# A change to a kernel

A Trainium2 kernel in raw Bass. Each change is traced through the code before it is run; then its result is given, and at the end why.

## The inputs

From the reference program:

~~~python
kernel_name = 'mk_dlrm_tower_d1_rec_r8_a5f686'
~~~

The reference program's inputs, by name, type and shape:

~~~text
dense_ctx: float32 [512, 16]
ids: int32 [512, 64]
tbl_0: float32 [125000, 16]
tbl_1: float32 [1250, 16]
tbl_2: float32 [12500, 16]
tbl_3: float32 [1000, 16]
tbl_4: float32 [125000, 16]
tbl_5: float32 [1250, 16]
tbl_6: float32 [1000, 16]
tbl_7: float32 [125000, 16]
tbl_8: float32 [12500, 16]
tbl_9: float32 [125000, 16]
tbl_10: float32 [1000, 16]
tbl_11: float32 [12500, 16]
tbl_12: float32 [125000, 16]
tbl_13: float32 [1000, 16]
tbl_14: float32 [1000, 16]
tbl_15: float32 [12500, 16]
tbl_16: float32 [1000, 16]
tbl_17: float32 [125000, 16]
tbl_18: float32 [1250, 16]
tbl_19: float32 [1000, 16]
tbl_20: float32 [125000, 16]
tbl_21: float32 [125000, 16]
tbl_22: float32 [1000, 16]
tbl_23: float32 [1250, 16]
tbl_24: float32 [12500, 16]
tbl_25: float32 [125000, 16]
tbl_26: float32 [1000, 16]
tbl_27: float32 [125000, 16]
tbl_28: float32 [1000, 16]
tbl_29: float32 [125000, 16]
tbl_30: float32 [1250, 16]
tbl_31: float32 [1250, 16]
tbl_32: float32 [1250, 16]
tbl_33: float32 [125000, 16]
tbl_34: float32 [125000, 16]
tbl_35: float32 [125000, 16]
tbl_36: float32 [1000, 16]
tbl_37: float32 [12500, 16]
tbl_38: float32 [12500, 16]
tbl_39: float32 [12500, 16]
tbl_40: float32 [12500, 16]
tbl_41: float32 [1250, 16]
tbl_42: float32 [1250, 16]
tbl_43: float32 [1250, 16]
tbl_44: float32 [1000, 16]
tbl_45: float32 [1250, 16]
tbl_46: float32 [1000, 16]
tbl_47: float32 [1000, 16]
tbl_48: float32 [12500, 16]
tbl_49: float32 [1000, 16]
tbl_50: float32 [1250, 16]
tbl_51: float32 [1000, 16]
tbl_52: float32 [1000, 16]
tbl_53: float32 [1000, 16]
tbl_54: float32 [1250, 16]
tbl_55: float32 [1000, 16]
tbl_56: float32 [12500, 16]
tbl_57: float32 [1250, 16]
tbl_58: float32 [1000, 16]
tbl_59: float32 [12500, 16]
tbl_60: float32 [1250, 16]
tbl_61: float32 [1250, 16]
tbl_62: float32 [12500, 16]
tbl_63: float32 [12500, 16]
W_top1: float32 [400, 512]
b_top1: float32 [512]
W_top2: float32 [512, 256]
b_top2: float32 [256]
W_top3: float32 [256, 1]
L0_rec_W0: float32 [128, 4096]
L0_rec_b0: float32 [128]
L0_rec_W1: float32 [128, 8192]
L0_rec_b1: float32 [128]
L0_rec_W2: float32 [128, 8192]
L0_rec_b2: float32 [128]
~~~

## The kernel

This version passes the check below. Parts that the changes do not touch are left out, as marked.

~~~python
from contextlib import ExitStack
import concourse.bass as bass
from concourse import mybir
ALU = mybir.AluOpType
ACT = mybir.ActivationFunctionType
AX = mybir.AxisListType
F32 = mybir.dt.float32
I32 = mybir.dt.int32
U32 = mybir.dt.uint32
FR = mybir.dt.float32r
P = 128
BATCH, FIELDS, EMBED, MAPS = 512, 64, 16, 128
HID1, HID2 = 512, 256
BB = P
NBB = BATCH // BB
COLS = 512
CB = COLS // EMBED
PER = BB // CB
NCB = BATCH // CB
HT, FT = 16, 8
NI0, NI1, NJ = FIELDS // HT, MAPS // HT, FIELDS // FT
GROUP = 4
RING = 3
X1_RING = 4
W2_PIECE, W2_RING = 4, 4
NP = FIELDS // W2_PIECE
NCH = COLS // P
X0_DMAS = NJ + NI0
GF = P // CB
NGA = FIELDS // GF
HALF = P // 2
PAIR = "pair"
L1_GROUPS = [[(0, 0), (0, 2), (0, 4), (0, 6)], [(0, 3), (0, 5), (0, 7), (3, 6)],
             [(1, 2), (1, 4), (1, 6), (2, 7)], [(1, 5), (1, 7), (2, 4), (2, 6)],
             [(PAIR, 0), (PAIR, 2)]]
L1_SPLIT = [2, 1, 2, 1, 0]
L1_PRODUCTS = [[(0, 0, 0, 2, 4)], [(0, 0, 3, 2, 3), (3, 3, 6, 1, 1)], [(0, 1, 2, 2, 3), (3, 2, 7, 1, 1)],
               [(0, 1, 5, 2, 2), (2, 2, 4, 2, 2)], []]
L2_GROUPS = [[[(i, j + n) for n in range(GROUP)] for i in range(s * NI1 // 2, (s + 1) * NI1 // 2)
              for j in range(0, NJ, GROUP)] for s in range(2)]
L2_SPLIT = [2, 1, 2, 2] * (NI1 // 4)
QF = FIELDS // 4
START_GROUPS = [[(0, 0)], [(0, 2), (0, 3), (1, 2), (PAIR, 0)], [(0, 5), (1, 4), (1, 5), (2, 4)],
                [(0, 7), (0, 4), (0, 6)], [(3, 6)], [(1, 6), (2, 7)], [(2, 6)], [(1, 7), (PAIR, 2)]]
START_SPLIT = [0, 0, 0, 2, 1, 2, 1, 0]
START_QUARTER = [0, 1, 2, 3, 3, 3, 3, 3]
START_PRODUCTS = [[(0, 0, 0, 1, 1)], [(0, 0, 2, 1, 2), (2, 1, 2, 1, 1)], [(0, 0, 5, 1, 1), (1, 1, 4, 1, 2), (3, 2, 4, 1, 1)],
                  [(0, 0, 7, 1, 1), (1, 0, 4, 2, 2)], [(0, 3, 6, 1, 1)], [(0, 1, 6, 1, 1), (1, 2, 7, 1, 1)],
                  [(0, 2, 6, 1, 1)], [(0, 1, 7, 1, 1)]]
QG = NGA // 4
FIRST, LAYER1, SECOND, START = range(4)
GROUPS = {FIRST: L2_GROUPS[0], LAYER1: L1_GROUPS, SECOND: L2_GROUPS[1], START: START_GROUPS}
SPLIT = {FIRST: L2_SPLIT, LAYER1: L1_SPLIT, SECOND: L2_SPLIT, START: START_SPLIT}
PRODUCTS = {LAYER1: L1_PRODUCTS, START: START_PRODUCTS}
PARTS = 4
NA, NB = len(L2_GROUPS[0]), len(L1_GROUPS)
NG = 2 * NA + NB
SB = sum(n > 0 for n in L1_SPLIT)
NS = 2 * NA + SB
assert NG * PER % RING == 0 and NI1 == 2 * X1_RING and SB % 2 == 0 and NA % 2 == 0 and NP % W2_RING == 0
assert all(len(tiles) >= n <= PARTS // 2 for place in GROUPS for tiles, n in zip(GROUPS[place], SPLIT[place]))
def tiles_of(groups, split, whole):
    return [tile for group, n in zip(groups, split) for tile in (group[:len(group) - n] if whole else group[len(group) - n:])]
L1_WHOLE, L1_PARTS = (tiles_of(L1_GROUPS, L1_SPLIT, whole) for whole in (True, False))
L2_WHOLE, L2_PARTS = (tiles_of(L2_GROUPS[0] + L2_GROUPS[1], L2_SPLIT * 2, whole) for whole in (True, False))
NPARTS = len(L1_PARTS) + len(L2_PARTS)
STEP = [(FIRST, x) for x in range(NA)] + [(LAYER1, x) for x in range(NB)] + [(SECOND, x) for x in range(NA)]
LAST_STEP = [(place, x) for place, x in STEP if place != LAYER1]
START_G = len(START_GROUPS)
START_S = sum(n > 0 for n in START_SPLIT)
def groups_before(c):
    return NG * c + START_G
def splits_before(c):
    return NS * c + START_S
def x2_use(c):
    return NCB * 2 - 1 if isinstance(c, int) and c == NCB - 1 else 2 * c + 2
def x0_use(c):
    return 0 if isinstance(c, int) and c == 0 else 2 * c - 1
def repeat_each(rows, n):
    (step, r), (cs, cols) = rows.ap
    return bass.AP(rows.tensor, rows.offset, [[step, r], [0, n], [cs, cols]])
def repeat_set(rows, n):
    (step, r), (cs, cols) = rows.ap
    return bass.AP(rows.tensor, rows.offset, [[0, n], [step, r], [cs, cols]])
def dlrm_tower(nc, ins, out):
    with ExitStack() as ctx:
        def sb(name, shape, dt=F32):
            return ctx.enter_context(nc.sbuf_tensor(name, shape, dt))
        def ps(name, shape):
            return ctx.enter_context(nc.psum_tensor(name, shape, F32))
        def sem(name):
            return ctx.enter_context(nc.semaphore(name))
        w0 = sb("w0", [P, len(L1_WHOLE), P])
        w1 = sb("w1", [P, len(L2_WHOLE), P])
        w_high = sb("w_high", [P, NPARTS, P], FR)
        w_low = sb("w_low", [P, NPARTS, P], FR)
        w2 = sb("w2", [P, W2_RING, W2_PIECE, P])
# ... lines 98 to 104 left out
        table_rows = sb("table_rows", [P, NCB, NGA], I32)
        first_row = sb("first_row", [P, NGA], I32)
        emb = sb("emb", [P, 2, NGA, EMBED])
        x0 = sb("x0", [FIELDS, COLS])
        x0f = sb("x0f", [P, 2, NJ, COLS])
        x0h = sb("x0h", [P, NI0, COLS])
        x1 = sb("x1", [P, COLS])
        x1h = sb("x1h", [P, X1_RING, COLS])
        prod = sb("prod", [P, RING, GROUP, COLS])
# ... lines 114 to 118 left out
        gram = sb("gram", [P, FIELDS, BB])
        sums = sb("sums", [P, 3, BATCH])
        staged = gram[:, :, :].rearrange("p f b -> p (f b)")
        parts_raw = staged[:, 0:NPARTS * P].rearrange("p (n o) -> p n o", o=P)
        n_second = len(L1_WHOLE) + len(L1_PARTS) - 2
        w0_second = staged[:, NPARTS * P:(NPARTS + n_second) * P].rearrange("p (n o) -> p n o", o=P)
        wt1 = x0f[:, 1, 0:4, :]
        wt2 = x0f[:, 1, 4:6, :].rearrange("p a n -> p (a n)").rearrange("p (k n) -> p k n", n=HID2)
        dense = x0f[0:EMBED, 1, 6, :]
        hid1 = x0f[:, 0, 0:4, :]
        hid2 = x0f[:, 0, 4:6, :]
        y = x0f[:, 0, 6, :]
        x0_dram = nc.dram_tensor("x0_dram", (NCB, FIELDS, COLS), F32, kind="Internal").ap()
        l1_ps = ps("l1_ps", [P, COLS])
        l2_ps = ps("l2_ps", [P, 2, COLS])
        t_ps = ps("t_ps", [P, COLS])
        g_ps = ps("g_ps", [P, 4, COLS])
# ... lines 136 to 139 left out
        gathered = [sem(f"gathered{r}") for r in range(2)]
        gathered0 = [sem(f"gathered0_{v}") for v in range(4)]
        bank_filled, bank_copied = sem("bank_filled"), sem("bank_copied")
        x0_stored, x0_in, x0_rows_in = sem("x0_stored"), sem("x0_in"), sem("x0_rows_in")
        x1h_in = [sem(f"x1h_in{r}") for r in range(X1_RING)]
        prod_ready, prod_used = sem("prod_ready"), sem("prod_used")
        high_ready, low_ready, split_used = sem("high_ready"), sem("low_ready"), sem("split_used")
        x1_ready, x2_ready = sem("x1_ready"), sem("x2_ready")
        sum1_done, sum2_done = sem("sum1_done"), sem("sum2_done")
        sum3_done = sem("sum3_done")
        gram_ps_done, gram_copied = sem("gram_ps_done"), sem("gram_copied")
        w2_in = [sem(f"w2_in{r}") for r in range(W2_RING)]
        w2_used = sem("w2_used")
        mlp_ps_done, mlp_ready = sem("mlp_ps_done"), sem("mlp_ready")
        out_written = sem("out_written")
        def walk(eng, step):
            for k in range(2):
                step(0, k, k)
            with eng.Fori(0, NBB - 1) as t:
                for k in range(2, PER + 2):
                    step(t, k, t * PER + k)
            for k in range(2, PER):
                step(NBB - 1, k, PER * (NBB - 1) + k)
        def layer3_pieces(k, c, place, x):
            if isinstance(c, int):
                return ()
            if k == PER and place == SECOND and x >= NA - 2:
                return (x - NA + 2,)
            if k == PER + 1 and place == FIRST:
                return (x + 2,)
            if k == PER + 1 and place == LAYER1:
                return (NA + 2 + x,) if x < NB - 1 else range(NA + 1 + NB, NP)
            return ()
        def is_last(c):
            return isinstance(c, int) and c == NCB - 1
        def groups(k, c):
            split = 0
            for n, (place, x) in enumerate(LAST_STEP if is_last(c) else STEP):
                yield n, place, x, (START_G + NG * k + n) % RING, split
                split += SPLIT[place][x] > 0
        def part_slots(place, x):
            at = PARTS // 2 * (sum(n > 0 for n in SPLIT[place][:x]) % 2)
            return slice(at, at + SPLIT[place][x])
        block = ctx.enter_context(nc.Block())
        @block.gpsimd
        def _(pool):
            def lookup(c, b, g, done):
                nc.gpsimd.indirect_dma_start(
                    out=emb[:, b, g, :], out_offset=None, in_=ins["table"],
                    in_offset=bass.IndirectOffsetOnAxis(ap=table_rows[:, c, g:g + 1].bitcast(U32), axis=0)).then_inc(done, 16)
            pool.wait_ge(rows_ready, 1)
            for c in range(NCB):
                if c >= 2:
                    pool.wait_ge(x0_stored, 16 * (c + 2))
                for g in range(NGA):
                    lookup(c, c % 2, g, gathered[c % 2] if c else gathered0[g // QG])
        @block.sync
        def _(sp):
            sp.dma_start(table_rows[:, :, :], ins["ids"]).then_inc(ids_in, 16)
            sp.dma_start(first_row[:, :], ins["first_row"]).then_inc(ids_in, 16)
            sp.dma_start(ident[:, :], ins["ident"]).then_inc(ident_in, 16)
            sp.dma_start(w0[:, :, :], ins["w0_first"][:, 0:len(L1_WHOLE), :]).then_inc(w0_in, 16)
            sp.dma_start(parts_raw[:, 0:len(L1_PARTS), :], ins["w0_first"][:, len(L1_WHOLE):, :]).then_inc(w0_in, 16)
            sp.dma_start(w0_second, ins["w0_second"]).then_inc(w0_in, 16)
            sp.dma_start(cin_bias[:, :], ins["cin_bias"]).then_inc(bias_in, 16)
            def store_x0(c, b, g, n):
                sp.dma_start(x0_dram[c, GF * g:GF * (g + n), :].rearrange("(g l) (b d) -> l b g d", l=GF, d=EMBED),
                             emb[:, b, g:g + n, :]).then_inc(x0_stored, 16)
            def load_x0h(c, i):
                sp.dma_start(x0h[:, i, :], repeat_each(x0_dram[c, HT * i:HT * (i + 1), :], FT)).then_inc(x0_in, 16)
            def load_x0f(c, b, j):
                sp.dma_start(x0f[:, b, j, :], repeat_set(x0_dram[c, FT * j:FT * (j + 1), :], HT)).then_inc(x0_in, 16)
            def load_x1(i):
                sp.dma_start(x1h[:, i % X1_RING, :],
                             repeat_each(x1[HT * i:HT * (i + 1), :], FT)).then_inc(x1h_in[i % X1_RING], 16)
            def load_w2(n):
                sp.dma_start(w2[:, n % W2_RING, :, :],
                             ins["w2"][:, n * W2_PIECE:(n + 1) * W2_PIECE, :]).then_inc(w2_in[n % W2_RING], 16)
            def refill_w2(t, first, end):
                for n in range(first, end):
                    sp.wait_ge(w2_used, t * NP + n + 1)
                    load_w2((n + W2_RING) % NP)
            for v in range(4):
                sp.wait_ge(gathered0[v], 16 * QG)
                store_x0(0, 0, QG * v, QG)
                if v:
                    sp.wait_ge(x0_in, 16 * 3 * v)
                sp.wait_ge(x0_stored, 16 * (v + 1))
                load_x0h(0, v)
                load_x0f(0, 0, 2 * v)
                load_x0f(0, 0, 2 * v + 1)
            sp.dma_start(x0[:, :], x0_dram[0]).then_inc(x0_rows_in, 16)
            sp.dma_start(pair_mask[:, :], ins["pair_mask"]).then_inc(mask_in, 16)
            sp.dma_start(parts_raw[:, len(L1_PARTS):, :], ins["w1_parts"]).then_inc(parts_in, 16)
            sp.dma_start(w1[:, :, :], ins["w1_whole"]).then_inc(w1_in, 16)
            sp.wait_ge(gathered[1], 16 * NGA)
            store_x0(1, 1, 0, NGA)
            for n in range(W2_RING):
                load_w2(n)
            sp.wait_ge(x1_ready, 1)
            for i in range(X1_RING):
                load_x1(i)
            def step(t, k, c):
                has_layer3 = k == PER + 1
                if not is_last(c):
                    if k == 0:
                        sp.wait_ge(prod_ready, START_G)
                    sp.wait_ge(x0_stored, 16 * (c + 5))
                    for i in range(NI0):
                        load_x0h(c + 1, i)
                    for j in range(NJ):
                        load_x0f(c + 1, (k + 1) % 2, j)
                    sp.wait_ge(bank_filled, x0_use(c) + 1)
                    sp.dma_start(x0[:, :], x0_dram[c + 1]).then_inc(x0_rows_in, 16)
                for i in range(X1_RING):
                    sp.wait_ge(prod_ready, groups_before(c) + 2 * i + 2)
                    load_x1(X1_RING + i)
                    if has_layer3:
                        refill_w2(t, 2 * i, 2 * i + 2)
                if has_layer3:
                    refill_w2(t, 2 * X1_RING, NP)
                if is_last(c):
                    return
                if not isinstance(c, int) or c < NCB - 2:
                    sp.wait_ge(gathered[k % 2], 16 * NGA * (PER // 2 * t + (k + 2 + k % 2) // 2))
                    store_x0(c + 2, k % 2, 0, NGA)
                sp.wait_ge(sum1_done, c + 2)
                load_x1(0)
                load_x1(1)
                for i in range(2, X1_RING):
                    sp.wait_ge(prod_ready, groups_before(c) + NA + NB + 2 * i + 2)
                    load_x1(i)
            walk(sp, step)
            sp.wait_ge(prod_ready, groups_before(NCB) - NB)
            sp.dma_start(wt1[:, 0:3, :], ins["wt1"][0:3 * P, :].rearrange("(k p) n -> p k n", p=P)).then_inc(mlp_in, 16)
            sp.dma_start(wt1[0:EMBED, 3, :], ins["wt1"][3 * P:3 * P + EMBED, :]).then_inc(mlp_in, 16)
            sp.dma_start(wt2, ins["wt2"].rearrange("(k p) n -> p k n", p=P)).then_inc(mlp_in, 16)
            sp.dma_start(dense, ins["dense"]).then_inc(mlp_in, 16)
            sp.dma_start(wt3[:, :], ins["wt3"]).then_inc(mlp_in, 16)
            sp.dma_start(bt1[:, :], ins["bt1"]).then_inc(mlp_in, 16)
            sp.dma_start(bt2[:, :], ins["bt2"]).then_inc(mlp_in, 16)
            refill_w2(NBB - 1, 0, NP - W2_RING)
            sp.wait_ge(mlp_ready, 7)
            sp.dma_start(out.rearrange("b a -> a b"), y[0:1, :]).then_inc(out_written, 16)
            sp.wait_ge(out_written, 16)
        @block.vector
        def _(dve):
            dve.wait_ge(ids_in, 32)
            nc.vector.tensor_tensor(table_rows[:, :, :], table_rows[:, :, :], first_row[:, :].unsqueeze(1).to_broadcast([P, NCB, NGA]),
                                    ALU.add).then_inc(rows_ready, 1)
            dve.wait_ge(w0_in, 16 * 3)
            n = 0
            for home, tiles in ((w0, L1_WHOLE), (parts_raw, L1_PARTS)):
                for at, (i, j) in enumerate(tiles):
                    if i == PAIR:
                        continue
                    rows = slice(HALF if j == 2 * i else 0, P)
                    nc.vector.tensor_tensor(home[rows, at, :], home[rows, at, :], w0_second[rows, n, :],
                                            ALU.add).then_inc(w0_folded, 1)
                    n += 1
            def weights_low(layer2):
                a, b = (len(L1_PARTS), NPARTS) if layer2 else (0, len(L1_PARTS))
                dve.wait_ge(w_high_ready, 1 + layer2)
                nc.vector.tensor_tensor(w_low[:, a:b, :], parts_raw[:, a:b, :], w_high[:, a:b, :].bitcast(F32),
                                        ALU.subtract).then_inc(w_low_ready, 1)
            def product(place, x, g, lows, buf, b):
                if not (isinstance(g, int) and g < RING):
                    dve.wait_ge(prod_used, g - (RING - 1))
                if not (isinstance(lows, int) and lows == 0):
                    dve.wait_ge(low_ready, lows)
                if place in PRODUCTS:
                    parts = [(prod[:, buf, s:s + n, :], x0h[:, i, :].unsqueeze(1).to_broadcast([P, n, COLS]),
                              x0f[:, b, j:j + (n - 1) * step + 1:step, :]) for s, i, j, step, n in PRODUCTS[place][x]]
                    for s, (kind, i) in enumerate(GROUPS[place][x]):
                        if kind == PAIR:
                            for rows, e in ((slice(HALF, P), i), (slice(0, HALF), i + 1)):
                                parts.append((prod[rows, buf, s, :], x0h[HALF:P, e, :], x0f[HALF:P, b, 2 * e + 1, :]))
                else:
                    i, j = GROUPS[place][x][0]
                    parts = [(prod[:, buf, :, :], x1h[:, i % X1_RING, :].unsqueeze(1).to_broadcast([P, GROUP, COLS]),
                              x0f[:, b, j:j + GROUP, :])]
                for to, left, right in parts:
                    made = nc.vector.tensor_tensor(to, left, right, ALU.mult)
                made.then_inc(prod_ready, 1)
            def low_part(place, x, split, buf):
                count = SPLIT[place][x]
                slots = part_slots(place, x)
                dve.wait_ge(high_ready, split + 1)
                nc.vector.tensor_tensor(low[:, slots, :], prod[:, buf, len(GROUPS[place][x]) - count:len(GROUPS[place][x]), :],
                                        high[:, slots, :].bitcast(F32), ALU.subtract).then_inc(low_ready, 1)
            def sum_dims(x, layer, c, done):
                nc.vector.tensor_reduce(sums[:, layer, bass.ds(c * CB, CB)],
                                        x[:, :].rearrange("p (b d) -> p b d", d=EMBED), AX.X, ALU.add).then_inc(done, 1)
            split = 0
            for x in range(START_G):
                if START_QUARTER.index(START_QUARTER[x]) == x:
                    dve.wait_ge(x0_in, 16 * 3 * (START_QUARTER[x] + 1))
                if START_QUARTER[x] == 3 and START_QUARTER[x - 1] < 3:
                    weights_low(0)
                product(START, x, x, sum(n > 0 for n in START_SPLIT[:max(x - RING + 1, 0)]), x % RING, 0)
                if x and START_SPLIT[x - 1]:
                    low_part(START, x - 1, split, (x - 1) % RING)
                    split += 1
            weights_low(1)
            dve.wait_ge(x1_ready, 1)
            sum_dims(x1, 0, 0, sum1_done)
            def step(t, k, c):
                g0, s0 = groups_before(c), splits_before(c)
                earlier = []
                for n, place, x, buf, split in groups(k, c):
                    if place != LAYER1 and x % 2 == 0:
                        dve.wait_ge(x1h_in[x // 2], 16 * (2 * c + (1 if place == FIRST else 2)))
                    if (place, x) == (LAYER1, 0):
                        dve.wait_ge(x0_in, 16 * X0_DMAS * (c + 2))
                    if n >= RING:
                        lows = s0 + earlier[n - RING]
                    elif k:
                        lows = s0 - (RING - 1) + n
# ... lines 358 to 385 left out
            def high_part(place, x, g, split, buf):
                count = SPLIT[place][x]
                slots = part_slots(place, x)
                if not (isinstance(split, int) and split < 2):
                    act.wait_ge(split_used, split - 1)
                act.wait_ge(prod_ready, g + 1)
                nc.scalar.activation(high[:, slots, :],
                                     prod[:, buf, len(GROUPS[place][x]) - count:len(GROUPS[place][x]), :],
                                     ACT.Copy).then_inc(high_ready, 1)
            def x0_diagonal(c, b):
                act.wait_ge(bank_filled, x0_use(c) + 1)
                for a in range(2):
                    made = nc.scalar.mul(x0d[:, b, :, a, :], t_ps[:, 0:NCH * FIELDS].rearrange("p (n f) -> p n f", f=FIELDS),
                                         pair_mask[:, a:a + 1])
                made.then_inc(bank_copied, 1)
            def store_x1():
                nc.scalar.activation(x1[:, :], l1_ps[:, :], ACT.Identity, bias=cin_bias[:, 0:1]).then_inc(x1_ready, 1)
            def store_x2(c, b):
                act.wait_ge(split_used, splits_before(c) + NS - SB * is_last(c))
                nc.scalar.activation(x2[:, :], l2_ps[:, b, :], ACT.Identity,
                                     bias=cin_bias[:, 1:2]).then_inc(x2_ready, 1)
            def store_x2t(c):
                act.wait_ge(bank_filled, x2_use(c) + 1)
                nc.scalar.activation(x2t[:, :, :].rearrange("p n h -> p (n h)"), t_ps[:, :],
                                     ACT.Copy).then_inc(bank_copied, 1)
            def store_gram(c, q, r):
                if r == 0:
                    act.wait_ge(gram_ps_done, c + 1)
                to = gram[:, :, q * CB:(q + 1) * CB].rearrange("h f (n r a) -> h r n a f", n=NCH, r=4)[:, r]
                nc.scalar.activation(to, g_ps[:, r, :].rearrange("h (n a f) -> h n a f", n=NCH, a=2),
                                     ACT.Copy).then_inc(gram_copied, 1)
            def store_sum3(t):
                act.wait_ge(sum3_done, t + 1)
                act.wait_ge(w2_used, NP * t + NP)
                nc.scalar.activation(sums[:, 2, bass.ds(t * BB, BB)], g_ps[:, 0, 0:BB], ACT.Identity,
                                     bias=bias3_sum[:, 0:1]).then_inc(sum3_done, 1)
# ... lines 422 to 471 left out
        def _(pe):
            def wait_bank(n):
                if not (isinstance(n, int) and n == 0):
                    pe.wait_ge(bank_copied, n)
            def turn(to, rows, n):
                a, m = rows.base_partition(), rows.partition_size()
                unit = ident[a:a + m, a:a + m]
                if n == 0:
                    return nc.tensor.matmul(to, rows, unit, start=True, stop=True)
                return nc.tensor.transpose(to, rows, unit)
            def transpose_x0(c):
                pe.wait_ge(x0_rows_in, 16 * (c + 1))
                wait_bank(x0_use(c))
                for n in range(NCH):
                    mm = turn(t_ps[:, n * FIELDS:(n + 1) * FIELDS], x0[:, n * P:(n + 1) * P], n)
                mm.then_inc(bank_filled, 1)
            def contract(place, x, g, split, buf, acc):
                tiles, count = GROUPS[place][x], SPLIT[place][x]
                start = (place, x) in ((FIRST, 0), (LAYER1, 0), (START, 0))
                stop = (place, x) in ((SECOND, NA - 1), (LAYER1, NB - 1), (START, len(START_GROUPS) - 1))
                layer1 = place in PRODUCTS
                pe.wait_ge(prod_ready, g + 1)
                for n, tile in enumerate(tiles[:len(tiles) - count]):
                    weights = w0[:, L1_WHOLE.index(tile), :] if layer1 else w1[:, L2_WHOLE.index(tile), :]
                    mm = nc.tensor.matmul(acc, weights, prod[:, buf, n, :], start=start and n == 0,
                                          stop=stop and not count and n == len(tiles) - 1)
                if count < len(tiles):
                    mm.then_inc(prod_used, 1)
                if not count:
                    return
                pe.wait_ge(low_ready, split + 1)
                slots = part_slots(place, x)
                for n, tile in enumerate(tiles[len(tiles) - count:]):
                    at = L1_PARTS.index(tile) if layer1 else len(L1_PARTS) + L2_PARTS.index(tile)
                    s = slots.start + n
                    mm = nc.tensor.matmul(acc, w_high[:, at, :], high[:, s, :], start=False, stop=False)
                    if n == 0 and count == len(tiles):
                        mm.then_inc(prod_used, 1)
                    nc.tensor.matmul(acc, w_high[:, at, :], low[:, s, :], start=False, stop=False)
                    mm = nc.tensor.matmul(acc, w_low[:, at, :], high[:, s, :], start=False,
                                          stop=stop and n == count - 1)
                mm.then_inc(split_used, 1)
            def transpose_x2(c):
                pe.wait_ge(x2_ready, c + 1)
                wait_bank(x2_use(c))
                for n in range(NCH):
                    mm = nc.tensor.transpose(t_ps[:, n * P:(n + 1) * P], x2[:, n * P:(n + 1) * P], ident[:, :])
                mm.then_inc(bank_filled, 1)
            def make_gram(c, b, n):
                if n == 0:
                    wait_bank(x2_use(c) + 1)
                for r in range(4):
                    rows = slice(32 * r, 32 * r + 32)
                    mm = nc.tensor.matmul(g_ps[:, r, n * P:(n + 1) * P], x2t[rows, n, :],
                                          x0d[rows, b, n, :, :].rearrange("p a f -> p (a f)"), start=True, stop=True)
                if n == NCH - 1:
                    mm.then_inc(gram_ps_done, 1)
            def layer3(t, n):
                pe.wait_ge(w2_in[n % W2_RING], 16 * (NP // W2_RING * t + n // W2_RING + 1))
                for e in range(W2_PIECE):
                    f = n * W2_PIECE + e
                    mm = nc.tensor.matmul(g_ps[:, 0, 0:BB], w2[:, n % W2_RING, e, :], gram[:, f, :],
                                          start=f == 0, stop=f == FIELDS - 1)
                mm.then_inc(w2_used, 1)
            pe.wait_ge(ident_in, 16)
            pe.wait_ge(w0_folded, n_second)
            split = 0
            for x in range(START_G):
                if x == START_QUARTER.index(3):
                    pe.wait_ge(w_low_ready, 1)
                contract(START, x, x, split, x % RING, l1_ps[:, :])
                split += START_SPLIT[x] > 0
            transpose_x0(0)
            pe.wait_ge(w1_in, 16)
            pe.wait_ge(w_low_ready, 2)
            def step(t, k, c):
                g0, s0 = groups_before(c), splits_before(c)
                for n, place, x, buf, split in groups(k, c):
# ... lines 550 to 557 left out
                    if k and place == SECOND and x < NCH:
                        if k == PER + 1 and x == 0:
                            pe.wait_ge(sum3_done, t + 2)
                        make_gram(c - 1, (k - 1) % 2, x)
                    if not is_last(c) and (place, x) == (SECOND, NCH):
                        transpose_x0(c + 1)
                    for n in layer3_pieces(k, c, place, x):
                        if n == 0:
                            pe.wait_ge(gram_copied, 4 * c)
                        layer3(t, n)
                if k:
                    pe.wait_ge(x2_ready, c)
            walk(pe, step)
            transpose_x2(NCB - 1)
            for n in range(NCH):
                make_gram(NCB - 1, (NCB - 1) % 2, n)
            pe.wait_ge(gram_copied, 4 * NCB)
            for n in range(NP):
                layer3(NBB - 1, n)
            pe.wait_ge(mlp_in, 16 * 7)
            pe.wait_ge(sum1_done, NCB)
            pe.wait_ge(sum2_done, NCB)
            pe.wait_ge(sum3_done, NBB + 1)
            for m in range(HID1 // P):
                for n in range(4):
# ... lines 583 to 596 left out
def kernel(**inputs):
# ... lines 598 to 601 left out
    w0, w1, w2 = a["L0_rec_W0"], a["L0_rec_W1"], a["L0_rec_W2"]
    w0_hf = w0.reshape(MAPS, NI0, HT, NJ, FT).transpose(1, 3, 2, 4, 0).reshape(NI0, NJ, P, MAPS)
    w0_fh = w0.reshape(MAPS, NJ, FT, NI0, HT).transpose(3, 1, 4, 2, 0).reshape(NI0, NJ, P, MAPS)
    w1_hf = w1.reshape(MAPS, NI1, HT, NJ, FT).transpose(1, 3, 2, 4, 0).reshape(NI1, NJ, P, MAPS)
    def w0_tile(i, j):
        if i == PAIR:
            return np.concatenate([w0_hf[j + 1, 2 * j + 3, HALF:], w0_hf[j, 2 * j + 1, HALF:]])
        return w0_hf[i, j]
    tables = [a[f"tbl_{f}"] for f in range(FIELDS)]
    first_row = np.cumsum([0] + [x.shape[0] for x in tables[:-1]]).astype(np.int32)
    l1_tiles = L1_WHOLE + L1_PARTS
    arrays = {
        "table": np.concatenate(tables),
        "first_row": np.repeat(first_row.reshape(NGA, GF).T, CB, axis=0),
        "ids": a["ids"].reshape(NCB, CB, NGA, GF).transpose(3, 1, 0, 2).reshape(P, NCB, NGA),
        "dense": a["dense_ctx"].T,
        "w0_first": np.stack([w0_tile(i, j) for i, j in l1_tiles], axis=1),
        "w0_second": np.stack([w0_fh[i, j] for i, j in l1_tiles if i != PAIR], axis=1),
        "w1_whole": np.stack([w1_hf[i, j] for i, j in L2_WHOLE], axis=1),
        "w1_parts": np.stack([w1_hf[i, j] for i, j in L2_PARTS], axis=1),
        "w2": w2.reshape(MAPS, MAPS, FIELDS).transpose(1, 2, 0),
# ... lines 623 to 632 left out
    aps = {name: nc.dram_tensor(f"in_{name}", x.shape, mybir.dt.from_np(x.dtype), kind="ExternalInput").ap()
           for name, x in arrays.items()}
    out = nc.dram_tensor("out", (BATCH, 1), F32, kind="ExternalOutput").ap()
# ... lines 636 to 639 left out
~~~

## The check

Each version is built for the chip and then run in the instruction-level simulator with its race detector on. The run must end, and the outputs must be finite and agree with the reference within bounds. A version can fail by a data race, a semaphore race, a deadlock, NaN or inf, wrong values, a read of memory that it has not written, or a refusal by the build. The simulator fills memory that was never written with NaN and refuses most reads of bytes that still belong to an earlier tile. The race detector takes semaphore waits and drains, with what follows from them, as order. Queue order serves between TensorE's matmuls and transposes, except in the row-tile case below; on another engine it does not order a compute instruction's write after an earlier compute instruction's read, whatever the distance. It also counts as data races, when nothing orders them, two engines on one PSUM bank and 32-partition quadrant, reads included; two matmuls from different row tiles of one tiling mode into one bank and quadrant; and two Pool instructions in which different Q7 cores both read or both write the same 16 partitions, the cores being counted from each operand's start partition. A wait on an engine's compute instruction covers its earlier compute instructions. Most reads of SBUF or PSUM bytes last written under another tensor's name are refused, padding included.

## Change 1, to the kernel above

~~~diff
--- before.py
+++ after.py
@@ -22,32 +22,31 @@
 GROUP = 4
 RING = 3
 X1_RING = 4
-W2_PIECE, W2_RING = 4, 4
+W2_PIECE, W2_RING = 4, 2
 NP = FIELDS // W2_PIECE
 NCH = COLS // P
-X0_DMAS = NJ + NI0
+X0_DMAS = NJ + 2 * NI0 + 6
+WRAP = FT + FT // 2
+STORES = WRAP // 4
 GF = P // CB
 NGA = FIELDS // GF
 HALF = P // 2
-PAIR = "pair"
-L1_GROUPS = [[(0, 0), (0, 2), (0, 4), (0, 6)], [(0, 3), (0, 5), (0, 7), (3, 6)],
-             [(1, 2), (1, 4), (1, 6), (2, 7)], [(1, 5), (1, 7), (2, 4), (2, 6)],
-             [(PAIR, 0), (PAIR, 2)]]
+PAIR, DIAG = "pair", "diag"
+SHIFTS = [(1, 4), (2, 3), (0,)]
+L1_GROUPS = [[(0, 2), (0, 3), (0, 4), (0, 5)], [(0, 6), (0, 7), (1, 4), (1, 5)],
+             [(1, 6), (1, 7), (2, 6), (2, 7)], [(PAIR, 0), (PAIR, 2), (DIAG, 0), (DIAG, 1)], [(DIAG, 2)]]
 L1_SPLIT = [2, 1, 2, 1, 0]
-L1_PRODUCTS = [[(0, 0, 0, 2, 4)], [(0, 0, 3, 2, 3), (3, 3, 6, 1, 1)], [(0, 1, 2, 2, 3), (3, 2, 7, 1, 1)],
-               [(0, 1, 5, 2, 2), (2, 2, 4, 2, 2)], []]
+L1_PRODUCTS = [[(0, 0, 2, 4)], [(0, 0, 6, 2), (2, 1, 4, 2)], [(0, 1, 6, 2), (2, 2, 6, 2)], [(2, DIAG, 0, 2)], []]
 L2_GROUPS = [[[(i, j + n) for n in range(GROUP)] for i in range(s * NI1 // 2, (s + 1) * NI1 // 2)
               for j in range(0, NJ, GROUP)] for s in range(2)]
 L2_SPLIT = [2, 1, 2, 2] * (NI1 // 4)
 QF = FIELDS // 4
-START_GROUPS = [[(0, 0)], [(0, 2), (0, 3), (1, 2), (PAIR, 0)], [(0, 5), (1, 4), (1, 5), (2, 4)],
-                [(0, 7), (0, 4), (0, 6)], [(3, 6)], [(1, 6), (2, 7)], [(2, 6)], [(1, 7), (PAIR, 2)]]
-START_SPLIT = [0, 0, 0, 2, 1, 2, 1, 0]
-START_QUARTER = [0, 1, 2, 3, 3, 3, 3, 3]
-START_PRODUCTS = [[(0, 0, 0, 1, 1)], [(0, 0, 2, 1, 2), (2, 1, 2, 1, 1)], [(0, 0, 5, 1, 1), (1, 1, 4, 1, 2), (3, 2, 4, 1, 1)],
-                  [(0, 0, 7, 1, 1), (1, 0, 4, 2, 2)], [(0, 3, 6, 1, 1)], [(0, 1, 6, 1, 1), (1, 2, 7, 1, 1)],
-                  [(0, 2, 6, 1, 1)], [(0, 1, 7, 1, 1)]]
-QG = NGA // 4
+START_GROUPS = [[(0, 2), (0, 3), (PAIR, 0)], [(1, 4), (0, 4), (0, 5)], [(1, 5)], [(0, 6), (0, 7), (2, 6), (2, 7)],
+                [(1, 6), (1, 7), (DIAG, 0), (DIAG, 1)], [(PAIR, 2), (DIAG, 2)]]
+START_SPLIT = [0, 2, 1, 2, 1, 0]
+START_QUARTER = [1, 2, 2, 3, 3, 3]
+START_PRODUCTS = [[(0, 0, 2, 2)], [(0, 1, 4, 1), (1, 0, 4, 2)], [(0, 1, 5, 1)], [(0, 0, 6, 2), (2, 2, 6, 2)],
+                  [(0, 1, 6, 2), (2, DIAG, 0, 2)], []]
 FIRST, LAYER1, SECOND, START = range(4)
 GROUPS = {FIRST: L2_GROUPS[0], LAYER1: L1_GROUPS, SECOND: L2_GROUPS[1], START: START_GROUPS}
 SPLIT = {FIRST: L2_SPLIT, LAYER1: L1_SPLIT, SECOND: L2_SPLIT, START: START_SPLIT}
@@ -58,6 +57,7 @@
 SB = sum(n > 0 for n in L1_SPLIT)
 NS = 2 * NA + SB
 assert NG * PER % RING == 0 and NI1 == 2 * X1_RING and SB % 2 == 0 and NA % 2 == 0 and NP % W2_RING == 0
+assert NP == NJ + NI0 + 2 * W2_RING and W2_PIECE * MAPS == COLS
 assert all(len(tiles) >= n <= PARTS // 2 for place in GROUPS for tiles, n in zip(GROUPS[place], SPLIT[place]))
 def tiles_of(groups, split, whole):
     return [tile for group, n in zip(groups, split) for tile in (group[:len(group) - n] if whole else group[len(group) - n:])]
@@ -68,6 +68,7 @@
 LAST_STEP = [(place, x) for place, x in STEP if place != LAYER1]
 START_G = len(START_GROUPS)
 START_S = sum(n > 0 for n in START_SPLIT)
+START_FIRST_SPLIT = [n > 0 for n in START_SPLIT].index(True)
 def groups_before(c):
     return NG * c + START_G
 def splits_before(c):
@@ -105,7 +106,8 @@
         table_rows = sb("table_rows", [P, NCB, NGA], I32)
         first_row = sb("first_row", [P, NGA], I32)
         emb = sb("emb", [P, 2, NGA, EMBED])
-        x0 = sb("x0", [FIELDS, COLS])
+        x0r = sb("x0r", [P, COLS])
+        x0s = sb("x0s", [P, 2, COLS])
         x0f = sb("x0f", [P, 2, NJ, COLS])
         x0h = sb("x0h", [P, NI0, COLS])
         x1 = sb("x1", [P, COLS])
@@ -120,7 +122,7 @@
         sums = sb("sums", [P, 3, BATCH])
         staged = gram[:, :, :].rearrange("p f b -> p (f b)")
         parts_raw = staged[:, 0:NPARTS * P].rearrange("p (n o) -> p n o", o=P)
-        n_second = len(L1_WHOLE) + len(L1_PARTS) - 2
+        n_second = len(L1_WHOLE) + len(L1_PARTS) - 1
         w0_second = staged[:, NPARTS * P:(NPARTS + n_second) * P].rearrange("p (n o) -> p n o", o=P)
         wt1 = x0f[:, 1, 0:4, :]
         wt2 = x0f[:, 1, 4:6, :].rearrange("p a n -> p (a n)").rearrange("p (k n) -> p k n", n=HID2)
@@ -128,7 +130,7 @@
         hid1 = x0f[:, 0, 0:4, :]
         hid2 = x0f[:, 0, 4:6, :]
         y = x0f[:, 0, 6, :]
-        x0_dram = nc.dram_tensor("x0_dram", (NCB, FIELDS, COLS), F32, kind="Internal").ap()
+        x0_dram = nc.dram_tensor("x0_dram", (NCB, NJ, WRAP, COLS), F32, kind="Internal").ap()
         l1_ps = ps("l1_ps", [P, COLS])
         l2_ps = ps("l2_ps", [P, 2, COLS])
         t_ps = ps("t_ps", [P, COLS])
@@ -140,7 +142,7 @@
         gathered = [sem(f"gathered{r}") for r in range(2)]
         gathered0 = [sem(f"gathered0_{v}") for v in range(4)]
         bank_filled, bank_copied = sem("bank_filled"), sem("bank_copied")
-        x0_stored, x0_in, x0_rows_in = sem("x0_stored"), sem("x0_in"), sem("x0_rows_in")
+        x0_stored, x0_in = sem("x0_stored"), sem("x0_in")
         x1h_in = [sem(f"x1h_in{r}") for r in range(X1_RING)]
         prod_ready, prod_used = sem("prod_ready"), sem("prod_used")
         high_ready, low_ready, split_used = sem("high_ready"), sem("low_ready"), sem("split_used")
@@ -149,7 +151,7 @@
         sum3_done = sem("sum3_done")
         gram_ps_done, gram_copied = sem("gram_ps_done"), sem("gram_copied")
         w2_in = [sem(f"w2_in{r}") for r in range(W2_RING)]
-        w2_used = sem("w2_used")
+        w2_used, w2_last_in = sem("w2_used"), sem("w2_last_in")
         mlp_ps_done, mlp_ready = sem("mlp_ps_done"), sem("mlp_ready")
         out_written = sem("out_written")
         def walk(eng, step):
@@ -180,6 +182,10 @@
         def part_slots(place, x):
             at = PARTS // 2 * (sum(n > 0 for n in SPLIT[place][:x]) % 2)
             return slice(at, at + SPLIT[place][x])
+        def stored(c):
+            return 16 * STORES * (c + 4)
+        w2_last = [x0f[:, 0, j, :] for j in range(NJ)] + [x0h[:, i, :] for i in range(NI0)]
+        w2_last = [home.rearrange("p (f o) -> p f o", o=P) for home in w2_last]
         block = ctx.enter_context(nc.Block())
         @block.gpsimd
         def _(pool):
@@ -190,9 +196,14 @@
             pool.wait_ge(rows_ready, 1)
             for c in range(NCB):
                 if c >= 2:
-                    pool.wait_ge(x0_stored, 16 * (c + 2))
-                for g in range(NGA):
-                    lookup(c, c % 2, g, gathered[c % 2] if c else gathered0[g // QG])
+                    pool.wait_ge(x0_stored, stored(c - 2))
+                if c == 0:
+                    for v in range(4):
+                        for g in (2 * v, 2 * v + 1, NJ + 2 * v, NJ + 2 * v + 1):
+                            lookup(0, 0, g, gathered0[v])
+                else:
+                    for g in range(NGA):
+                        lookup(c, c % 2, g, gathered[c % 2])
         @block.sync
         def _(sp):
             sp.dma_start(table_rows[:, :, :], ins["ids"]).then_inc(ids_in, 16)
@@ -202,13 +213,22 @@
             sp.dma_start(parts_raw[:, 0:len(L1_PARTS), :], ins["w0_first"][:, len(L1_WHOLE):, :]).then_inc(w0_in, 16)
             sp.dma_start(w0_second, ins["w0_second"]).then_inc(w0_in, 16)
             sp.dma_start(cin_bias[:, :], ins["cin_bias"]).then_inc(bias_in, 16)
-            def store_x0(c, b, g, n):
-                sp.dma_start(x0_dram[c, GF * g:GF * (g + n), :].rearrange("(g l) (b d) -> l b g d", l=GF, d=EMBED),
-                             emb[:, b, g:g + n, :]).then_inc(x0_stored, 16)
+            def store_x0(c, b, j, n):
+                for part in range(STORES):
+                    at = part % 2 * NJ + j
+                    sp.dma_start(x0_dram[c, j:j + n, GF * part:GF * (part + 1), :].rearrange("j l (b d) -> l b j d", d=EMBED),
+                                 emb[:, b, at:at + n, :]).then_inc(x0_stored, 16)
             def load_x0h(c, i):
-                sp.dma_start(x0h[:, i, :], repeat_each(x0_dram[c, HT * i:HT * (i + 1), :], FT)).then_inc(x0_in, 16)
+                for j in range(2):
+                    sp.dma_start(x0h[j * HALF:(j + 1) * HALF, i, :],
+                                 repeat_each(x0_dram[c, 2 * i + j, 0:FT, :], FT)).then_inc(x0_in, 16)
             def load_x0f(c, b, j):
-                sp.dma_start(x0f[:, b, j, :], repeat_set(x0_dram[c, FT * j:FT * (j + 1), :], HT)).then_inc(x0_in, 16)
+                sp.dma_start(x0f[:, b, j, :], repeat_set(x0_dram[c, j, 0:FT, :], HT)).then_inc(x0_in, 16)
+            def load_diagonal(c):
+                for to, shifts in ((x0r[:, :], (0, 0)), (x0s[:, 0, :], SHIFTS[0]), (x0s[:, 1, :], SHIFTS[1])):
+                    for half, shift in enumerate(shifts):
+                        sp.dma_start(to[half * HALF:(half + 1) * HALF, :],
+                                     x0_dram[c, :, shift:shift + FT, :]).then_inc(x0_in, 16)
             def load_x1(i):
                 sp.dma_start(x1h[:, i % X1_RING, :],
                              repeat_each(x1[HT * i:HT * (i + 1), :], FT)).then_inc(x1h_in[i % X1_RING], 16)
@@ -220,20 +240,20 @@
                     sp.wait_ge(w2_used, t * NP + n + 1)
                     load_w2((n + W2_RING) % NP)
             for v in range(4):
-                sp.wait_ge(gathered0[v], 16 * QG)
-                store_x0(0, 0, QG * v, QG)
+                sp.wait_ge(gathered0[v], 16 * NGA // 4)
+                store_x0(0, 0, 2 * v, 2)
                 if v:
-                    sp.wait_ge(x0_in, 16 * 3 * v)
-                sp.wait_ge(x0_stored, 16 * (v + 1))
+                    sp.wait_ge(x0_in, 16 * 4 * v)
+                sp.wait_ge(x0_stored, 16 * STORES * (v + 1))
                 load_x0h(0, v)
                 load_x0f(0, 0, 2 * v)
                 load_x0f(0, 0, 2 * v + 1)
-            sp.dma_start(x0[:, :], x0_dram[0]).then_inc(x0_rows_in, 16)
+            load_diagonal(0)
             sp.dma_start(pair_mask[:, :], ins["pair_mask"]).then_inc(mask_in, 16)
             sp.dma_start(parts_raw[:, len(L1_PARTS):, :], ins["w1_parts"]).then_inc(parts_in, 16)
             sp.dma_start(w1[:, :, :], ins["w1_whole"]).then_inc(w1_in, 16)
             sp.wait_ge(gathered[1], 16 * NGA)
-            store_x0(1, 1, 0, NGA)
+            store_x0(1, 1, 0, NJ)
             for n in range(W2_RING):
                 load_w2(n)
             sp.wait_ge(x1_ready, 1)
@@ -244,31 +264,36 @@
                 if not is_last(c):
                     if k == 0:
                         sp.wait_ge(prod_ready, START_G)
-                    sp.wait_ge(x0_stored, 16 * (c + 5))
+                    sp.wait_ge(x0_stored, stored(c + 1))
                     for i in range(NI0):
                         load_x0h(c + 1, i)
                     for j in range(NJ):
                         load_x0f(c + 1, (k + 1) % 2, j)
                     sp.wait_ge(bank_filled, x0_use(c) + 1)
-                    sp.dma_start(x0[:, :], x0_dram[c + 1]).then_inc(x0_rows_in, 16)
+                    load_diagonal(c + 1)
                 for i in range(X1_RING):
                     sp.wait_ge(prod_ready, groups_before(c) + 2 * i + 2)
                     load_x1(X1_RING + i)
                     if has_layer3:
-                        refill_w2(t, 2 * i, 2 * i + 2)
+                        refill_w2(t, 2 * i + 2, 2 * i + 4)
                 if has_layer3:
-                    refill_w2(t, 2 * X1_RING, NP)
+                    refill_w2(t, 2 * X1_RING + 2, NP)
                 if is_last(c):
+                    for n, home in enumerate(w2_last):
+                        sp.dma_start(home, ins["w2"][:, (n + W2_RING) * W2_PIECE:(n + W2_RING + 1) * W2_PIECE, :]
+                                     ).then_inc(w2_last_in, 16)
                     return
                 if not isinstance(c, int) or c < NCB - 2:
                     sp.wait_ge(gathered[k % 2], 16 * NGA * (PER // 2 * t + (k + 2 + k % 2) // 2))
-                    store_x0(c + 2, k % 2, 0, NGA)
+                    store_x0(c + 2, k % 2, 0, NJ)
                 sp.wait_ge(sum1_done, c + 2)
                 load_x1(0)
                 load_x1(1)
                 for i in range(2, X1_RING):
                     sp.wait_ge(prod_ready, groups_before(c) + NA + NB + 2 * i + 2)
                     load_x1(i)
+                if k == PER:
+                    refill_w2(t, 0, 2)
             walk(sp, step)
             sp.wait_ge(prod_ready, groups_before(NCB) - NB)
             sp.dma_start(wt1[:, 0:3, :], ins["wt1"][0:3 * P, :].rearrange("(k p) n -> p k n", p=P)).then_inc(mlp_in, 16)
@@ -278,7 +303,9 @@
             sp.dma_start(wt3[:, :], ins["wt3"]).then_inc(mlp_in, 16)
             sp.dma_start(bt1[:, :], ins["bt1"]).then_inc(mlp_in, 16)
             sp.dma_start(bt2[:, :], ins["bt2"]).then_inc(mlp_in, 16)
-            refill_w2(NBB - 1, 0, NP - W2_RING)
+            for n in range(W2_RING):
+                sp.wait_ge(w2_used, (NBB - 1) * NP + n + 1)
+                load_w2(NP - W2_RING + n)
             sp.wait_ge(mlp_ready, 7)
             sp.dma_start(out.rearrange("b a -> a b"), y[0:1, :]).then_inc(out_written, 16)
             sp.wait_ge(out_written, 16)
@@ -291,9 +318,9 @@
             n = 0
             for home, tiles in ((w0, L1_WHOLE), (parts_raw, L1_PARTS)):
                 for at, (i, j) in enumerate(tiles):
-                    if i == PAIR:
+                    if i == DIAG and j == 2:
                         continue
-                    rows = slice(HALF if j == 2 * i else 0, P)
+                    rows = slice(0, HALF if i == DIAG and j == 0 else P)
                     nc.vector.tensor_tensor(home[rows, at, :], home[rows, at, :], w0_second[rows, n, :],
                                             ALU.add).then_inc(w0_folded, 1)
                     n += 1
@@ -308,12 +335,16 @@
                 if not (isinstance(lows, int) and lows == 0):
                     dve.wait_ge(low_ready, lows)
                 if place in PRODUCTS:
-                    parts = [(prod[:, buf, s:s + n, :], x0h[:, i, :].unsqueeze(1).to_broadcast([P, n, COLS]),
-                              x0f[:, b, j:j + (n - 1) * step + 1:step, :]) for s, i, j, step, n in PRODUCTS[place][x]]
+                    parts = []
+                    for s, i, j, n in PRODUCTS[place][x]:
+                        left, right = (x0r[:, :], x0s[:, j:j + n, :]) if i == DIAG else (x0h[:, i, :], x0f[:, b, j:j + n, :])
+                        parts.append((prod[:, buf, s:s + n, :], left.unsqueeze(1).to_broadcast([P, n, COLS]), right))
                     for s, (kind, i) in enumerate(GROUPS[place][x]):
                         if kind == PAIR:
-                            for rows, e in ((slice(HALF, P), i), (slice(0, HALF), i + 1)):
-                                parts.append((prod[rows, buf, s, :], x0h[HALF:P, e, :], x0f[HALF:P, b, 2 * e + 1, :]))
+                            for rows, e, j in ((slice(0, HALF), i, 2 * i + 1), (slice(HALF, P), i + 1, 2 * i + 2)):
+                                parts.append((prod[rows, buf, s, :], x0h[rows, e, :], x0f[rows, b, j, :]))
+                        if (kind, i) == (DIAG, 2):
+                            parts.append((prod[0:HALF, buf, s, :], x0r[0:HALF, :], x0r[0:HALF, :]))
                 else:
                     i, j = GROUPS[place][x][0]
                     parts = [(prod[:, buf, :, :], x1h[:, i % X1_RING, :].unsqueeze(1).to_broadcast([P, GROUP, COLS]),
@@ -331,10 +362,13 @@
                 nc.vector.tensor_reduce(sums[:, layer, bass.ds(c * CB, CB)],
                                         x[:, :].rearrange("p (b d) -> p b d", d=EMBED), AX.X, ALU.add).then_inc(done, 1)
             split = 0
+            first_diagonal = [x for x in range(START_G) if DIAG in [kind for kind, _ in START_GROUPS[x]]][0]
             for x in range(START_G):
                 if START_QUARTER.index(START_QUARTER[x]) == x:
-                    dve.wait_ge(x0_in, 16 * 3 * (START_QUARTER[x] + 1))
-                if START_QUARTER[x] == 3 and START_QUARTER[x - 1] < 3:
+                    dve.wait_ge(x0_in, 16 * 4 * (START_QUARTER[x] + 1))
+                if x == first_diagonal:
+                    dve.wait_ge(x0_in, 16 * X0_DMAS)
+                if x == START_FIRST_SPLIT:
                     weights_low(0)
                 product(START, x, x, sum(n > 0 for n in START_SPLIT[:max(x - RING + 1, 0)]), x % RING, 0)
                 if x and START_SPLIT[x - 1]:
@@ -480,10 +514,10 @@
                     return nc.tensor.matmul(to, rows, unit, start=True, stop=True)
                 return nc.tensor.transpose(to, rows, unit)
             def transpose_x0(c):
-                pe.wait_ge(x0_rows_in, 16 * (c + 1))
+                pe.wait_ge(x0_in, 16 * X0_DMAS * (c + 1))
                 wait_bank(x0_use(c))
                 for n in range(NCH):
-                    mm = turn(t_ps[:, n * FIELDS:(n + 1) * FIELDS], x0[:, n * P:(n + 1) * P], n)
+                    mm = turn(t_ps[:, n * FIELDS:(n + 1) * FIELDS], x0r[0:FIELDS, n * P:(n + 1) * P], n)
                 mm.then_inc(bank_filled, 1)
             def contract(place, x, g, split, buf, acc):
                 tiles, count = GROUPS[place][x], SPLIT[place][x]
@@ -492,8 +526,9 @@
                 layer1 = place in PRODUCTS
                 pe.wait_ge(prod_ready, g + 1)
                 for n, tile in enumerate(tiles[:len(tiles) - count]):
-                    weights = w0[:, L1_WHOLE.index(tile), :] if layer1 else w1[:, L2_WHOLE.index(tile), :]
-                    mm = nc.tensor.matmul(acc, weights, prod[:, buf, n, :], start=start and n == 0,
+                    rows = slice(0, HALF if tile == (DIAG, 2) else P)
+                    weights = w0[rows, L1_WHOLE.index(tile), :] if layer1 else w1[:, L2_WHOLE.index(tile), :]
+                    mm = nc.tensor.matmul(acc, weights, prod[rows, buf, n, :], start=start and n == 0,
                                           stop=stop and not count and n == len(tiles) - 1)
                 if count < len(tiles):
                     mm.then_inc(prod_used, 1)
@@ -526,18 +561,17 @@
                                           x0d[rows, b, n, :, :].rearrange("p a f -> p (a f)"), start=True, stop=True)
                 if n == NCH - 1:
                     mm.then_inc(gram_ps_done, 1)
-            def layer3(t, n):
-                pe.wait_ge(w2_in[n % W2_RING], 16 * (NP // W2_RING * t + n // W2_RING + 1))
+            def layer3(n, piece):
                 for e in range(W2_PIECE):
                     f = n * W2_PIECE + e
-                    mm = nc.tensor.matmul(g_ps[:, 0, 0:BB], w2[:, n % W2_RING, e, :], gram[:, f, :],
+                    mm = nc.tensor.matmul(g_ps[:, 0, 0:BB], piece[:, e, :], gram[:, f, :],
                                           start=f == 0, stop=f == FIELDS - 1)
                 mm.then_inc(w2_used, 1)
             pe.wait_ge(ident_in, 16)
             pe.wait_ge(w0_folded, n_second)
             split = 0
             for x in range(START_G):
-                if x == START_QUARTER.index(3):
+                if x == START_FIRST_SPLIT:
                     pe.wait_ge(w_low_ready, 1)
                 contract(START, x, x, split, x % RING, l1_ps[:, :])
                 split += START_SPLIT[x] > 0
@@ -564,7 +598,8 @@
                     for n in layer3_pieces(k, c, place, x):
                         if n == 0:
                             pe.wait_ge(gram_copied, 4 * c)
-                        layer3(t, n)
+                        pe.wait_ge(w2_in[n % W2_RING], 16 * (NP // W2_RING * t + n // W2_RING + 1))
+                        layer3(n, w2[:, n % W2_RING, :, :])
                 if k:
                     pe.wait_ge(x2_ready, c)
             walk(pe, step)
@@ -573,7 +608,12 @@
                 make_gram(NCB - 1, (NCB - 1) % 2, n)
             pe.wait_ge(gram_copied, 4 * NCB)
             for n in range(NP):
-                layer3(NBB - 1, n)
+                if W2_RING <= n < NP - W2_RING:
+                    pe.wait_ge(w2_last_in, 16 * len(w2_last))
+                    layer3(n, w2_last[n - W2_RING])
+                else:
+                    pe.wait_ge(w2_in[n % W2_RING], 16 * (NP // W2_RING * (NBB - 1) + 1 + (n >= W2_RING)))
+                    layer3(n, w2[:, n % W2_RING, :, :])
             pe.wait_ge(mlp_in, 16 * 7)
             pe.wait_ge(sum1_done, NCB)
             pe.wait_ge(sum2_done, NCB)
@@ -603,20 +643,26 @@
     w0_hf = w0.reshape(MAPS, NI0, HT, NJ, FT).transpose(1, 3, 2, 4, 0).reshape(NI0, NJ, P, MAPS)
     w0_fh = w0.reshape(MAPS, NJ, FT, NI0, HT).transpose(3, 1, 4, 2, 0).reshape(NI0, NJ, P, MAPS)
     w1_hf = w1.reshape(MAPS, NI1, HT, NJ, FT).transpose(1, 3, 2, 4, 0).reshape(NI1, NJ, P, MAPS)
-    def w0_tile(i, j):
+    w0_by_field = w0.reshape(MAPS, FIELDS, FIELDS)
+    def w0_tile(i, j, second):
+        if i == DIAG:
+            h = np.arange(FIELDS)
+            halves = [(h, h // FT * FT + (h + shift) % FT) for shift in (SHIFTS[j] * 2)[:2]]
+            return np.concatenate([(w0_by_field[:, f, h] if second else w0_by_field[:, h, f]).T for h, f in halves])
+        of = w0_fh if second else w0_hf
         if i == PAIR:
-            return np.concatenate([w0_hf[j + 1, 2 * j + 3, HALF:], w0_hf[j, 2 * j + 1, HALF:]])
-        return w0_hf[i, j]
+            return np.concatenate([of[j, 2 * j + 1, :HALF], of[j + 1, 2 * j + 2, HALF:]])
+        return of[i, j]
     tables = [a[f"tbl_{f}"] for f in range(FIELDS)]
     first_row = np.cumsum([0] + [x.shape[0] for x in tables[:-1]]).astype(np.int32)
     l1_tiles = L1_WHOLE + L1_PARTS
     arrays = {
         "table": np.concatenate(tables),
-        "first_row": np.repeat(first_row.reshape(NGA, GF).T, CB, axis=0),
-        "ids": a["ids"].reshape(NCB, CB, NGA, GF).transpose(3, 1, 0, 2).reshape(P, NCB, NGA),
+        "first_row": np.repeat(first_row.reshape(NJ, 2, GF).transpose(2, 1, 0).reshape(GF, NGA), CB, axis=0),
+        "ids": a["ids"].reshape(NCB, CB, NJ, 2, GF).transpose(4, 1, 0, 3, 2).reshape(P, NCB, NGA),
         "dense": a["dense_ctx"].T,
-        "w0_first": np.stack([w0_tile(i, j) for i, j in l1_tiles], axis=1),
-        "w0_second": np.stack([w0_fh[i, j] for i, j in l1_tiles if i != PAIR], axis=1),
+        "w0_first": np.stack([w0_tile(i, j, False) for i, j in l1_tiles], axis=1),
+        "w0_second": np.stack([w0_tile(i, j, True) for i, j in l1_tiles if (i, j) != (DIAG, 2)], axis=1),
         "w1_whole": np.stack([w1_hf[i, j] for i, j in L2_WHOLE], axis=1),
         "w1_parts": np.stack([w1_hf[i, j] for i, j in L2_PARTS], axis=1),
         "w2": w2.reshape(MAPS, MAPS, FIELDS).transpose(1, 2, 0),
~~~

### Trace

1. The diff, in order.
- Constants: `W2_RING` 4 to 2, `X0_DMAS` 12 to 22, new `WRAP` = 12, `STORES` = 3, `SHIFTS`, and DIAG tiles in the layer 1 and start groups.
- New `START_FIRST_SPLIT`. Buffer `x0` becomes `x0r` and `x0s`; `x0_dram` is reshaped; `x0_rows_in` is dropped; `w2_last_in` is added.
- Pool gathers go in a new order. `store_x0` issues 3 DMAs, `load_x0h` 2, and `load_diagonal` 6, all loads counting on `x0_in`.
- `refill_w2` ranges move. The last w2 pieces go into `x0f[:, 0]` and `x0h`.
- DVE: fold, products, waits on `x0_in`. PE: transpose source, 64-row matmul, `layer3` waits.
- Host: weight tiles, `first_row`, `ids`.

2. Tile lists. `L1_GROUPS` has 4+4+4+4+1 = 17 tiles, with splits of 6, so 11 whole. START has 3+3+1+4+4+2 = 17. Its split tails are (0,4),(0,5); (1,5); (2,6),(2,7); (DIAG,1), the same six as in `L1_PARTS`. `n_second` = 16, and only (DIAG,2) is skipped. `NP` = 16 = 8+4+4, so the assert holds.

3. Do the tiles cover the pairs? Blocks of 8 fields: (0,2..7), (1,4..7), (2,6..7) leave blocks 0x1, 2x3, 4x5, 6x7 and the diagonals. PAIR 0 has rows 0:64 = block 0 x block 1, and rows 64:128 = `x0h[.., 1]` = block 3 x block 2. The host takes `of[0, 1, :HALF]` and `of[1, 2, HALF:]`, which match. DIAG shifts 1, 4, 2, 3, 0 cover the rest. Shift 4 already meets both directions, and the fold stops at row 64 for j = 0. The coverage is exact.

4. Space. `x0` 2048 B goes; `x0r` 2048 B and `x0s` 4096 B come, net +4096. `w2` shrinks by 2 x 2048 = 4096 B, and `w0` by 512 B. Growth is negative.

5. DRAM rows. Part 0 stores rows 0..3, part 1 rows 4..7, part 2 rows 8..11 again from the first half (`part % 2`). Shift 4 reads rows 4..11, inside `WRAP` = 12. `stored(0)` = 192 = 4 quarters x 48, and `stored(1)` = 240 after one more 3-DMA store. The counts agree.

6. Start-up x0 loads. Each v issues 2 + 1 + 1 = 4 DMAs, or 64 increments. Before v = 1, 2, 3, sync runs `sp.wait_ge(x0_in, 16 * 4 * v)`: 64, 128, 192. DVE's first wait, x = 0 with quarter 1, is 128. Before 128 has been observed no later load is issued, so only v = 0 and v = 1 can meet it. At x = 1, quarter 2, the wait is 192, and v = 3 is issued only after sync saw 192. Both waits name one set of increments.

7. Is the quarter 3 wait equally exact? At x = 3 DVE runs `dve.wait_ge(x0_in, 16 * 4 * (START_QUARTER[x] + 1))`, which is 256. Sync at v = 3 issues `load_x0h(0, 3)`, `load_x0f(0, 0, 6)` and `load_x0f(0, 0, 7)`, then the next line is `load_diagonal(0)`. No wait on `x0_in` for 256 stands between. The six diagonal DMAs add 96 to the same semaphore, up to 352 = 16 x 22. So from 192 on, ten DMAs worth 160 are in flight and the wait needs 64 of them. Four diagonal loads can supply all 64.

8. Does queue order close it? All ten come from sync. The Trainium skill's DMA page says completion is not FIFO per issuing engine, and that with DMAs in flight sharing one semaphore a partial count does not say which data landed. Queue order gives nothing. Does another wait cover the data? The group at x = 3 is `[(0, 0, 6, 2), (2, 2, 6, 2)]`, which reads `x0f[:, 0, 6:8, :]`, exactly the destinations of v = 3. DVE's other waits there are `prod_used`, `low_ready`, from x = 1 on `w_high_ready` and, from x = 2 on, `high_ready`; none follows from the v = 3 loads. The 352 wait comes at `first_diagonal` = 4, one group too late.

9. Was this so before? The old quarter 3 wait was 192 out of 12 DMAs, and the following x0 load counted on `x0_rows_in`. The next `x0_in` DMAs came after `prod_ready` reached `START_G`. The removed separate semaphore is what made the old wait exact.

10. Steady state. DVE waits 352 x (c+2) before LAYER1 0, and PE waits 352 x (c+1). For c = 0, the next block's loads follow `prod_ready` 6, reached after DVE saw 352. Loads for c + 2 follow sync's waits on later `prod_ready` counts, which pass LAYER1. These are full totals. The overwrite of `x0r` additionally waits for `bank_filled`, which covers PE's transpose; DVE's diagonal reads lie before those same `prod_ready` counts.

11. w2 ring. Pieces 0 and 1 are used at k = PER, SECOND x = 6, 7; `refill_w2(t, 0, 2)` then waits `w2_used` 16t+1 and 16t+2 and loads 2 and 3. In the next step, i = 0 waits for pieces 2 and 3, consumed at FIRST x = 0, 1; i = 3 for 8 and 9 at x = 6, 7. The remaining 10..15 fall in LAYER1. No cycle appears in the printed lines (partly left out: PE, step).

12. Last pieces. The final block has c = 15 in buffer 1, so `x0f[:, 0]` and `x0h` were last read by earlier products, covered by `prod_ready`. PE waits `w2_last_in` 16 x 12, a full total. The 64-row (DIAG,2) matmul starts at row 0 and is the only such tile in `l1_ps`, so no two row tiles of one mode meet.

13. Weighing. The single fault found is the 256 wait on `x0_in`, which increments from the v = 3 loads and from the diagonal loads can both meet. It exists on every schedule as a property of the increments, and occurs in the start phase. The unordered read of `x0f` planes 6 and 7 is its data side and might be named instead. The forecast is a semaphore race.

Verdict before the run: it fails with a semaphore race (chance of passing: 5 in 100).

### Result

The version failed with a semaphore race.

~~~text
SemaphoreRace: DVE (I-1665) waits for semaphore $121 x0_in >= 256, which can be met by SP (I-879) (incremented it to 208), SP (I-880) (incremented it to 224), SP (I-881) (incremented it to 240), SP (I-882) (incremented it to 256) and also by SP (I-884) (incremented it to 288), SP (I-885) (incremented it to 304), SP (I-886) (incremented it to 320), SP (I-887) (incremented it to 336): on hardware the wait may pass after either.
~~~

## Trying a fix

Step 7 found this fault: DVE's start wait for `x0_in` >= 256 can be met by I-879 to I-882 or by I-884 to I-887, because sync issues `load_diagonal(0)` with no wait between. Sync has to observe 256 first. One wait there keeps the single semaphore and the full count of 352.

~~~diff
--- before.py
+++ after.py
@@ -249,4 +249,5 @@
                 load_x0f(0, 0, 2 * v)
                 load_x0f(0, 0, 2 * v + 1)
+            sp.wait_ge(x0_in, 16 * 4 * 4)
             load_diagonal(0)
             sp.dma_start(pair_mask[:, :], ins["pair_mask"]).then_inc(mask_in, 16)
~~~

Only the sixteen loads of the four quarters, 256 in all, can now meet DVE's wait; the diagonal increments are ordered after them. The new wait depends on no consumer, so it adds no cycle, and `X0_DMAS` stays 22. Later `x0_in` waits name full totals. The remaining risk is a second fault hidden by this early stop, above all in the left-out ACT lines, the `w2` ring or the values. Chance of passing: 85 in 100.

The patched version passed the check.

The pass confirms that sync's wait for 256 before `load_diagonal(0)` removes the ambiguity, and no second fault showed in the simulator; the patched version was not run on a chip. This cures the fault. It gives up the overlap of v = 3's loads with the diagonal loads and with the mask and weight loads queued behind them. Raising DVE's quarter 3 wait to the full 352 is another place to mend, not tried.

## Why change 1 failed

The rule is in the race message and in the Trainium skill's DMA page: completion is not FIFO per issuing engine, and a partial count on a shared semaphore does not say which data landed. Before the change the quarter 3 wait was 192, the full total of block 0's twelve `x0_in` DMAs, and the row load counted on `x0_rows_in`.

By that page a chip could be harmed: DVE could read `x0f[:, 0, 6:8, :]` before it has landed.

The trace in hindsight. The forecast was right, by the right cause. Step 7 decided it, and step 8 supplied the rule.

Step 8 is false in "exactly the destinations of v = 3": v = 3 also fills `x0h[:, 3, :]` with two DMAs. The group at x = 3 reads only `x0f` planes 6 and 7 of that set; its `x0h` planes, 0 and 2, were loaded earlier. Its list of DVE's other waits also names `low_ready` too early: `lows` is 0 up to x = 3, so DVE first waits on `low_ready` at x = 4. Neither slip touches the forecast.

The counts of tiles, DMAs, stores and w2 pieces recount correctly.

The patched version keeps the 352 waits of step 10 and the parts that steps 11 and 12 treat, so its pass bears those steps out in the simulator. The data side named in step 13 is not reported by the message, and the patched version does not have it.

To carry over. When new DMAs are put on a semaphore that already has an intermediate wait, count what is in flight at that wait: its value must be the full total of everything issued on that semaphore until that count is known to have been reached, whether a later DMA is ordered after the wait itself or after the increments that the wait counts.
